# A change to a kernel

A Trainium2 kernel in raw Bass. Each change is traced through the code before it is run; then its result is given, and at the end why.

## The inputs

From the reference program:

~~~python
kernel_name = 'mk_xattn_ffn_d1_seqx_r4_b34ea5'
~~~

The reference program's inputs, by name, type and shape:

~~~text
x: float32 [8, 256, 256]
ctx_1024: float32 [8, 77, 256]
L0_xattn_ln_gamma: float32 [256]
L0_xattn_ln_beta: float32 [256]
L0_xattn_w_q: float32 [256, 1024]
L0_xattn_w_kv: float32 [256, 2048]
L0_xattn_w_out: float32 [1024, 256]
L0_xattn_b_out: float32 [256]
L0_xattn_gate: float32 [1]
L0_ffn_w_gate: int32 [768, 256]
L0_ffn_w_up: int32 [768, 256]
L0_ffn_w_down: int32 [256, 768]
~~~

## The kernel

This version passes the check below. Parts that the changes do not touch are left out, as marked.

~~~python
from contextlib import ExitStack
import concourse.bass as bass
from concourse import mybir
F32 = mybir.dt.float32
F32R = mybir.dt.float32r
I32 = mybir.dt.int32
ACT = mybir.ActivationFunctionType
ALU = mybir.AluOpType
AXIS_X = mybir.AxisListType.X
P = 128
BANK = 512
HEADS = 16
EPS = 1e-5
RSQRT_SEED = 0x5F3759DF
# ... lines 15 to 30 stand in the diff
                     w_gate, w_up, w_down, out):
    B, S, D = x.shape
    K = ctx_in.shape[1]
    INNER = w_q.shape[1]
    DH = INNER // HEADS
    HID = w_gate.shape[0]
    DC = D // P
    NT = S // P
    IC = INNER // P
    FC = HID // P
# ... lines 41 to 43 left out
    CR = B * K
    RC = (CR + P - 1) // P
    HALF = B // 2
    HC = HALF * K
# ... lines 48 to 52 left out
    WP = 4
    VS = 4
    LN_STEPS = 2 + 9
    X_STEPS = 4 + 12
    assert HB * K <= BANK and DC == 2 and NT == 2 and 2 * DH == P and RC == VS + 1 and K <= P
    x_dram = x.rearrange("b (t p) d -> p b t d", p=P)
    out_dram = out.rearrange("b (t p) d -> p b t d", p=P)
    ctx_rows = ctx_in.rearrange("b k d -> (b k) d")
    v_scratch = nc.dram_tensor("v_scratch", (CR, INNER), F32, kind="Internal").ap()
    whole, weights_in, parts_in, before_loop = ExitStack(), ExitStack(), ExitStack(), ExitStack()
    with whole:
        def sem(name):
            return whole.enter_context(nc.semaphore(name))
        def sb(name, shape, dt=F32, where=whole):
            return where.enter_context(nc.sbuf_tensor(name, shape, dt))
# ... lines 68 to 71 left out
        ident = sb("ident", [P, P])
        gamma = sb("gamma", [P, DC])
        beta = sb("beta", [P, DC])
        tgate = sb("tgate", [P, 1])
        bias = sb("bias", [P, D])
        consts = sb("consts", [P, 3, B * NT])
        mean1 = sb("mean1", [P, B * NT])
        rstd1 = sb("rstd1", [P, B * NT])
        largest = sb("largest", [P, 3])
        largest_row = sb("largest_row", [P, 1])
        largest_of_all = sb("largest_of_all", [1, 1])
        inexact = sb("inexact", [1, 1], I32)
        x_ln = sb("x_ln", [P, NT, D])
# ... lines 85 to 91 stand in the diff
            half1 = sb("half1", [P, B * NT], where=weights_in)
            tmp1 = sb("tmp1", [P, B * NT], where=weights_in)
        wg = sb("wg", [P, DC, HID], F32R)
        wu = sb("wu", [P, DC, HID], F32R)
        wd = sb("wd", [P, FC, D], F32R)
        with parts_in:
            ctx_raw = sb("ctx_raw", [P, RC, D], where=parts_in)
# ... lines 99 to 101 left out
            wq_raw = sb("wq_raw", [P, DC, INNER], where=parts_in)
        t_all = sb("t_all", [P, DC, B, HK])
        with before_loop:
# ... lines 105 to 108 left out
            wg_raw = sb("wg_raw", [P, FC, D], where=before_loop)
            wu_raw = sb("wu_raw", [P, FC, D], where=before_loop)
            wd_raw = sb("wd_raw", [P, DC, HID], where=before_loop)
# ... lines 112 to 118 left out
        probs = sb("probs", [P, NU, GK])
        top = sb("top", [P, NU, HG])
        total = sb("total", [P, NU, HG])
# ... lines 122 to 128 stand in the diff
        with ExitStack() as raw_read:
            wu_t = sb("wu_t", [P, DC, HID], where=raw_read)
            wd_t = sb("wd_t", [P, FC, D], where=raw_read)
# ... lines 132 to 148 left out
        ps = whole.enter_context(nc.psum_tensor("ps", [P, 8, BANK], F32))
        ps_s = ps[:, 0:4, :].rearrange("p (u r) n -> p u r n", u=2)
        ps_p = ps[:, 4:6, :]
# ... lines 152 to 159 stand in the diff
        s_wkh, s_wkl = sem("wk_hi_ready"), sem("wk_lo_ready")
        s_wvh, s_wvl = sem("wv_hi_ready"), sem("wv_lo_ready")
        s_woh, s_wol = sem("wo_hi_ready"), sem("wo_lo_ready")
        s_float = [sem(f"{n}_made_float") for n in ("wg", "wu", "wd")]
        s_large = [sem(f"largest_of_{n}") for n in ("wg", "wu", "wd")]
        s_row, s_rows = sem("largest_of_a_partition"), sem("largest_of_partitions_transposed")
        s_flag = sem("inexact_flag_step")
        s_wf = [sem(f"{n}_in_place") for n in ("wg", "wu", "wd")]
        s_tgate, s_bias = sem("tanh_gate_ready"), sem("bias_ready")
        s_stat, s_aggr, s_ln = sem("x_stats_done"), sem("x_aggr_done"), sem("x_norm_step")
        xln_in, xres_in, v_in, y_out = sem("xln_in"), sem("xres_in"), sem("v_in"), sem("y_out")
        scores_done, pt_done, pv_done = sem("scores_done"), sem("pt_done"), sem("pv_done")
        xt_done, x2t_done, gu_done = sem("xt_done"), sem("x2t_done"), sem("gu_done")
        down_done, proj_done = sem("down_done"), sem("proj_done")
        max_done, sub_done, sum_done, rec_done = sem("max_done"), sem("sub_done"), sem("sum_done"), sem("rec_done")
        olo_done, x2lo_done, gated, hid_done = sem("olo_done"), sem("x2lo_done"), sem("gated"), sem("hid_done")
        x1_done, stat_done, ln_step, x1hat_done = sem("x1_done"), sem("stat_done"), sem("ln_step"), sem("x1hat_done")
        aggr_done, spare_cleared = sem("aggr_done"), sem("spare_cleared")
        consts_set = sem("consts_set")
        xhat_done, y_done = sem("xhat_done"), sem("y_done")
        exp_done, pt_copied, ohi_done = sem("exp_done"), sem("pt_copied"), sem("ohi_done")
        thi_done, tanh_done, hhi_done = sem("thi_done"), sem("tanh_done"), sem("hhi_done")
        x2hi_done, xn_done, xnhi_done = sem("x2hi_done"), sem("xn_done"), sem("xnhi_done")
        probs_done, tlo_done, hlo_done = sem("probs_done"), sem("tlo_done"), sem("hlo_done")
        xres_biased, xnlo_done = sem("xres_biased"), sem("xnlo_done")
        shared = [n for n in PE_ORDER if n in ("X1T", "XT", "G0", "G1", "G2", "G3", "G4", "G5", "D0", "D1", "O0", "O1")]
        bank = {n: i % 2 for i, n in enumerate(shared)}
        def last_user(b, name):
            at = shared.index(name) - 2
# ... lines 189 to 205 left out
        def wait(eng, s, value):
            if isinstance(value, int) and value <= 0:
                return
            eng.wait_ge(s, value)
        jobs = [("ctx", r) for r in range(RC)]
        for step in "k0 k1 k2 w0 w1 k3 k4 w2 w3 k5 k6 k7".split():
            jobs += [("k" if step[0] == "k" else "wq", int(step[1:]))]
        jobs += [("t", i, n, c) for i in range(IC) for n in range(2) for c in range(DC)]
        first_t, last_t = jobs.index(("t", 0, 0, 0)), len(jobs) - 1
        first_v = len(jobs)
        jobs += [("v", r, n) for r in range(RC) for n in range(2)]
        last_v = len(jobs) - 1
# ... lines 218 to 221 left out
        other = 6 + 1 - bank["XT"]
        def banks_of(n):
# ... lines 224 to 226 left out
            if j[0] == "k":
                at = 2 * ((j[1] + 1) % 3)
                return [at, at + 1]
            if j[0] == "wq":
                return [6 + j[1] % 2]
            if j[0] == "t":
# ... lines 233 to 244 stand in the diff
        dve_jobs += [job_of(s) for s in DVE_START if job_of(s) is not None]
        dve_jobs += [copied_at[s] for s in DVE_ORDER if s in copied_at]
        by_act = {n: i + 1 for i, n in enumerate(act_jobs)}
        by_dve = {n: i + 1 for i, n in enumerate(dve_jobs)}
        holder, before = {}, []
# ... lines 250 to 252 left out
        def evacuated(eng, n):
            if n in by_act:
                eng.wait_ge(s_act, by_act[n])
            if n in by_dve:
                eng.wait_ge(s_dve, by_dve[n])
# ... lines 258 to 263 stand in the diff
            return ps[:, f, :] if last(b) else ps_m[:, bank[f"G{f}"], :]
        def rows(r):
            return min(P, CR - r * P)
        def psum_of(n):
# ... lines 268 to 270 left out
            if j[0] == "v":
                return ps[0:rows(j[1]), b, :]
            if j[0] == "k":
                return ps[:, b:b + 2, 0:HC]
# ... lines 275 to 284 stand in the diff
                return wu_t[:, :, j[1] * 2 * P:(j[1] + 1) * 2 * P]
            if j[0] == "wd":
                return wd_t[:, 2 * j[1]:2 * j[1] + 2, :]
# ... lines 288 to 299 left out
        def rsqrt(step, r, v, half, tmp):
            tt = nc.gpsimd.tensor_tensor
            n = v.shape[1]
            step(tt(half, v, consts[:, 1, 0:n], ALU.mult))
            step(nc.gpsimd.tensor_scalar(r.bitcast(I32), v.bitcast(I32), -0.5, RSQRT_SEED, ALU.mult, ALU.add))
            for _ in range(3):
                step(tt(tmp, r, r, ALU.mult))
                step(tt(tmp, tmp, half, ALU.mult))
                step(tt(tmp, tmp, consts[:, 2, 0:n], ALU.add))
                step(tt(r, tmp, r, ALU.mult))
        def start(order, stages):
            for name in order:
                part, fn, *args = stages.get(name, (None, None))
                if part == "start":
                    fn(*args)
                elif part == "next":
# ... lines 316 to 343 stand in the diff
            def load_res(b):
                if isinstance(b, int) and b == 0:
                    sp.wait_ge(s_job, last_v + 1)
                if isinstance(b, int) and b == 1:
                    sp.wait_ge(s_wf[0], 16)
# ... lines 349 to 357 stand in the diff
            def load_v(n):
# ... lines 359 to 397 stand in the diff
            mm = nc.tensor.matmul
            def job(n):
                j = jobs[n]
# ... lines 401 to 403 left out
                if n >= first_f:
                    claim(0, {m: s for s, m in stand_in.items()}[n])
                    pe.wait_ge(xn_done, DC)
                o = psum_of(n)
                if kind == "ctx":
                    m = rows(j[1])
                    for c in range(DC):
# ... lines 411 to 423 stand in the diff
                            ins = mm(o[:, n2, :], wk_lo[:, c, ws], ct_hi[:, c, cols], start=False, stop=c == DC - 1)
                if kind == "wq":
                    if j[1] == 0:
                        pe.wait_ge(s_in["wq"], 16)
# ... lines 428 to 454 left out
                if kind in ("wg", "wu", "wd"):
                    if j[1] == 0:
                        which = ("wg", "wu", "wd").index(kind)
                        pe.wait_ge(s_float[which], 1)
                        if which > 0:
                            pe.wait_ge(s_large[which - 1], 1)
                    for a in range(2):
                        for c in range(2):
# ... lines 463 to 466 left out
                            else:
                                raw = wg_raw if kind == "wg" else wu_raw
                                ins = nc.tensor.transpose(o[:, c, a * P:(a + 1) * P],
                                                          raw[:, 2 * j[1] + a, c * P:(c + 1) * P], ident[:])
                ins.then_inc(s_job, 1)
            def warm_up(at, times):
                for _ in range(times):
# ... lines 474 to 481 stand in the diff
            for n in range(first_v):
                job(n)
                if n == RC - 1:
                    warm_up(7, WARM_UP[1])
# ... lines 486 to 491 left out
            def scores(b, u):
                g, t = divmod(u, NT)
                if u == 0:
                    pe.wait_ge(xnhi_done, b + 1)
                    pe.wait_ge(xnlo_done, b + 1)
                if t == 0:
# ... lines 498 to 504 stand in the diff
                    cols = slice((g * HG + r * HB) * K, (g * HG + (r + 1) * HB) * K)
                    for c in range(DC):
                        mm(o, xn_hi[:, c, qs], t_hi[:, c, cols], start=c == 0, stop=False)
# ... lines 508 to 510 left out
            def transpose_probs(b, g, t):
# ... lines 512 to 516 left out
                for q in range(2):
                    m = 2 * t + q
                    if m < 2:
                        wait(pe, olo_done, NU * b + 2 * g + m - 1)
# ... lines 521 to 537 left out
                                     v[:, gh * DH:(gh + 1) * DH], pt[:, h, :], start=True, stop=True)
                    ins.then_inc(pv_done, 1)
            def transpose_x(n):
# ... lines 541 to 546 stand in the diff
                        ins = nc.tensor.transpose(ps_m[:, bank["XT"], c * Q + t * P:c * Q + (t + 1) * P],
                                                  x_hat[:, t, c * P:(c + 1) * P], ident[:])
# ... lines 549 to 577 left out
            def last_down(general):
                for f in range(FC):
                    pe.wait_ge(hlo_done, FC * (B - 1) + f + 1)
# ... lines 581 to 603 left out
            def project(b, t):
                if isinstance(b, int) and b == 0 and t == 0:
                    pe.wait_ge(s_wol, 1)
# ... lines 607 to 617 left out
            def stages_of(general):
                stages = {"X1T": ("ffn", transpose_x1), "XT": ("next", transpose_x)}
                for u in range(NU):
                    stages[f"S{u}"] = ("next" if u < HOISTED else "now", scores, u)
                    stages[f"T{u}"] = ("now", transpose_probs, u // NT, u % NT)
                for t in range(NT):
                    stages[f"V{t}"] = ("now", values, t)
                    stages[f"D{t}"] = ("ffn", down, t, general)
                    stages[f"O{t}"] = ("now", project, t)
                for f in range(FC):
                    stages[f"G{f}"] = ("ffn", gate_up, f, general)
                stages["job"], stages["fill"] = job, lambda name: job(stand_in[name])
# ... lines 630 to 649 stand in the diff
                    for part in parts(n):
                        ins = nc.scalar.copy(part[1], part[0])
# ... lines 652 to 658 stand in the diff
                act.wait_ge(s_wk[i], 16)
                nc.scalar.copy(wk_hi[:, :, cols], wk_raw[:, :, cols]).then_inc(s_wkh, 1)
            def wout_hi():
# ... lines 662 to 678 stand in the diff
            def copy_pt(b, g, t):
                for q in range(2):
                    m = 4 * g + 2 * t + q
                    act.wait_ge(pt_done, 8 * b + m + 1)
# ... lines 683 to 689 stand in the diff
                for i in range(2):
                    n = 2 * g + i
# ... lines 692 to 697 stand in the diff
                if isinstance(n, int) and n == 0:
                    act.wait_ge(s_job, last_t + 1)
                    act.wait_ge(s_dve, max(by_dve[m] for m in by_dve if m <= last_t))
                    act.wait_ge(s_act, max(by_act[m] for m in by_act if m <= last_t))
                if not (isinstance(n, int) and n == 0):
                    act.wait_ge(scores_done, NU * (n - 1) + NT * (g + 1))
                    act.wait_ge(tlo_done, 2 * (n - 1) + g + 1)
                nc.scalar.copy(t_hi[:, :, g * GK:(g + 1) * GK],
                               t_all[:, :, n, g * GK:(g + 1) * GK]).then_inc(thi_done, 1)
            def affine_x(n):
                act.wait_ge(xt_done, n + 1)
                if not (isinstance(n, int) and n == 0):
                    act.wait_ge(xnhi_done, n)
                    act.wait_ge(xnlo_done, n)
                for c in range(DC):
                    nc.scalar.activation(xn[:, c, :], ps_m[:, bank["XT"], c * Q:(c + 1) * Q], ACT.Identity,
                                         scale=gamma[:, c:c + 1], bias=beta[:, c:c + 1]).then_inc(xn_done, 1)
                act.wait_ge(xn_done, DC * (n + 1))
                if not (isinstance(n, int) and n == 0):
                    act.wait_ge(scores_done, NU * n)
                nc.scalar.copy(xn_hi[:], xn[:]).then_inc(xnhi_done, 1)
            def split_x2(b):
                act.wait_ge(x2t_done, b)
                nc.scalar.copy(x2_hi[:], ps_m[:, bank["X1T"], :].rearrange("p (c q) -> p c q", c=DC)).then_inc(x2hi_done, 1)
# ... lines 722 to 727 left out
            def split_h(b, f):
                act.wait_ge(hid_done, FC * (b - 1) + f + 1)
                nc.scalar.copy(h_hi[:, f, :], hid[:, f % 2, :]).then_inc(hhi_done, 1)
            stages = {"X1": ("ffn", split_x2), "X": ("next", affine_x),
                      "Ta": ("next", split_t, 0), "Tb": ("next", split_t, 1)}
            for u in range(NU):
                stages[f"E{u}"] = ("next" if u < HOISTED else "now", exponentials, u)
                stages[f"C{u}"] = ("now", copy_pt, u // NT, u % NT)
            for g in range(2):
                stages[f"O{g}"] = ("now", copy_o, g)
# ... lines 738 to 746 stand in the diff
            pool.wait_ge(s_ident0, 1)
            nc.gpsimd.affine_select(out=ident[:], in_=ident[:], compare_op=ALU.not_equal, fill=1.0,
# ... lines 749 to 756 left out
            pool.wait_ge(s_in["wv"], 16)
            nc.gpsimd.tensor_copy(wv_hi, wv_raw[:]).then_inc(s_wvh, 1)
            pool.wait_ge(s_wvh, 1)
            nc.gpsimd.tensor_tensor(wv_lo, wv_raw[:], wv_hi.bitcast(F32), ALU.subtract).then_inc(s_wvl, 1)
            steps = [0]
# ... lines 762 to 777 stand in the diff
            def normalise(b, u):
                pool.wait_ge(rec_done, NU * b + u + 1)
                p = probs[:, u, :].rearrange("p (h k) -> p h k", k=K)
                nc.gpsimd.tensor_tensor(p, p, total[:, u, :].unsqueeze(2).to_broadcast([P, HG, K]),
                                        ALU.mult).then_inc(probs_done, 1)
# ... lines 783 to 794 left out
            def bias_x(b):
                if isinstance(b, int) and b == 0:
                    pool.wait_ge(s_bias, 1)
                pool.wait_ge(xres_in, 16 * (b + 1))
                nc.gpsimd.tensor_tensor(residual_of(b), residual_of(b), bias[:].unsqueeze(1).to_broadcast([P, NT, D]),
                                        ALU.add).then_inc(xres_biased, 1)
            stages = {"Ta": ("next", split_t, 0), "Tb": ("next", split_t, 1), "B": ("now", bias_x),
                      "X": ("next", split_xn)}
            for u in range(NU):
# ... lines 804 to 812 stand in the diff
                dve.wait_ge(s_job, n + 1)
                if n < first_t:
                    dve.wait_ge(s_act, by_act[n])
                    for psum, hi, lo in parts(n):
# ... lines 817 to 840 stand in the diff
                nc.vector.tensor_reduce(largest[:, i:i + 1], raw[:].rearrange("p a b -> p (a b)"), AXIS_X, ALU.max,
                                        apply_absolute_value=True).then_inc(s_large[i], 1)
            def largest_of_partition():
                for s in s_large:
                    dve.wait_ge(s, 1)
# ... lines 846 to 866 stand in the diff
                if not (isinstance(b, int) and b == 0):
                    dve.wait_ge(sub_done, NU * (b - 1) + u + 1)
                nc.vector.reduce_max(top[:, u, :].rearrange("p (r h) -> p r h", r=2), s, AXIS_X).then_inc(max_done, 1)
# ... lines 870 to 876 left out
            def sums(b, u):
# ... lines 878 to 880 left out
                nc.vector.reduce_sum(total[:, u, :], probs[:, u, :].rearrange("p (h k) -> p h k", k=K),
                                     AXIS_X).then_inc(sum_done, 1)
                dve.wait_ge(sum_done, NU * b + u + 1)
                nc.vector.reciprocal(total[:, u, :], total[:, u, :]).then_inc(rec_done, 1)
            def split_o(b, g):
                for i in range(2):
                    n = 2 * g + i
                    dve.wait_ge(ohi_done, NU * b + n + 1)
                    if n == 0:
                        wait(dve, proj_done, NT * b)
                        if isinstance(b, int) and b == 0:
                            dve.wait_ge(s_wol, 1)
                    nc.vector.tensor_tensor(o_lo[:, 2 * n:2 * n + 2, :],
                                            ps_p[:, i, :].rearrange("p (i q) -> p i q", i=2),
                                            o_hi[:, 2 * n:2 * n + 2, :].bitcast(F32), ALU.subtract).then_inc(olo_done, 1)
            def split_x2(b):
                dve.wait_ge(x2hi_done, b)
                nc.vector.tensor_tensor(x2_lo[:], ps_m[:, bank["X1T"], :].rearrange("p (c q) -> p c q", c=DC),
                                        x2_hi[:].bitcast(F32), ALU.subtract).then_inc(x2lo_done, 1)
            def hidden(b, f):
# ... lines 901 to 904 left out
                nc.vector.scalar_tensor_tensor(hid[:, f % 2, :], tanh_g[:, f % 2, :], 1.0,
                                               gate_up_psum(b, f)[:, 0:Q], ALU.add, ALU.mult).then_inc(gated, 1)
                dve.wait_ge(gated, n + 1)
# ... lines 908 to 915 stand in the diff
                for t in range(NT):
                    col = NT * n + t
                    at = slice(col, col + 1) if isinstance(n, int) else bass.ds(col, 1)
                    nc.vector.tensor_scalar(x_hat[:, t, :], x_ln[:, t, :], mean1[:, at], rstd1[:, at],
                                            ALU.subtract, ALU.mult).then_inc(xhat_done, 1)
            def result(b, t):
                dve.wait_ge(down_done, NT * (b - 1) + t + 1)
                x1 = residual_of(b, 1)[:, t, :]
                nc.vector.scalar_tensor_tensor(x1, ps_m[:, bank[f"D{t}"], 0:D], 0.5 * QUANT ** 3, x1, ALU.mult, ALU.add).then_inc(y_done, 1)
            def residual(b, t):
# ... lines 926 to 929 left out
                nc.vector.scalar_tensor_tensor(x1, ps_m[:, bank[f"O{t}"], 0:D], tgate[:, 0:1], x1,
                                               ALU.mult, ALU.add).then_inc(x1_done, 1)
                dve.wait_ge(x1_done, NT * b + t + 1)
                nc.vector.bn_stats(stats[:, t, :], x1).then_inc(stat_done, 1)
            def aggregate(b):
                dve.wait_ge(stat_done, NT * (b + 1))
                nc.vector.memset(spare[:], 0.0).then_inc(spare_cleared, 1)
                for t in range(NT):
                    nc.vector.bn_aggr(mv[:, t, :], stats[:, t, :]).then_inc(aggr_done, 1)
                norm_scale(b)
            def norm_scale(b):
                dve.wait_ge(aggr_done, NT * (b + 1))
                done = [LN_STEPS * b]
                def step(ins):
                    done[0] += 1
                    ins.then_inc(ln_step, 1)
                    if done[0] < LN_STEPS * (b + 1):
                        dve.wait_ge(ln_step, done[0])
# ... lines 948 to 955 left out
            def normalise_x1(b):
                dve.wait_ge(ln_step, LN_STEPS * (b + 1))
                for t in range(NT):
                    nc.vector.tensor_scalar(x1_hat[:, t, :], residual_of(b, 1)[:, t, :], mv[:, t, 0:1], rstd[:, t:t + 1],
                                            ALU.subtract, ALU.mult).then_inc(x1hat_done, 1)
# ... lines 961 to 965 left out
            for t in range(NT):
                stages[f"O{t}"] = ("now", split_o, t)
                stages[f"Y{t}"] = ("ffn", result, t)
# ... lines 969 to 983 stand in the diff
    import numpy as np
    import concourse.bacc as bacc
    from concourse.bass_utils import run_bass_kernel_spmd
    nc = bacc.Bacc("TRN2", target_bir_lowering=False, num_devices=1)
    arrays, args = {}, []
    for name in _INS:
        a = np.ascontiguousarray(inputs[name])
        arrays[f"in_{name}"] = a
        args.append(nc.dram_tensor(f"in_{name}", a.shape, mybir.dt.from_np(a.dtype), kind="ExternalInput").ap())
    shape = arrays["in_x"].shape
    args.append(nc.dram_tensor("out", shape, F32, kind="ExternalOutput").ap())
# ... lines 995 to 997 left out
~~~

## The check

Each version is built for the chip and then run in the instruction-level simulator with its race detector on. The run must end, and the outputs must be finite and agree with the reference within bounds. A version can fail by a data race, a semaphore race, a deadlock, NaN or inf, wrong values, a read of memory that it has not written, or a refusal by the build. The simulator fills memory that was never written with NaN and refuses most reads of bytes that still belong to an earlier tile.

## Change 1, to the kernel above

~~~diff
--- before.py
+++ after.py
@@ -15,16 +15,18 @@
 HOISTED = 2
 PE_ORDER = "T0 S2 T1 X1T S3 V0 XT G0 G1 T2 G2 S0 T3 G3 G4 V1 G5 S1 O0 O1 D0 D1".split()
 DVE_ORDER = "LN1 M2 LN Z2 X1 M3 O0 H0 Z3 H1 H2 M0 H3 H4 O1 H5 M1 Z0 Z1 R0 R1 AG Y0 Y1".split()
-ACT_ORDER = "Ta C0 C1 X1 E2 O0 X t0 E3 Tb t1 h0 t2 C2 h1 C3 t3 h2 E0 t4 O1 h3 t5 h4 h5 E1".split()
-POOL_ORDER = "P2 Ta X P3 h0 B h1 h2 h3 Tb h4 h5 P0 P1".split()
+ACT_ORDER = "Ta C0 C1 X1 E2 O0 X WO t0 E3 Tb t1 h0 t2 C2 h1 C3 t3 h2 E0 t4 O1 h3 t5 h4 h5 E1".split()
+POOL_ORDER = "P2 Ta X P3 h0 B WO h1 h2 h3 Tb h4 h5 P0 P1 XS2".split()
 SP_ORDER = "LN RES V OUT".split()
-PE_START = "v0 v2 v1 XT v3 v4 v5 FL S0 v6 S1 v7 v8 v9".split()
-ACT_START = "Ta X v3 v2 v1 v5 v4 Tb v6 E0 E1 WO".split()
-DVE_START = "F0 LN v0 F2 B0 F1 B2 B1 BC BR M0 M1 Z0 v7 v8 v9 Z1".split()
-POOL_START = "XS Ta X Tb P0 P1 WO".split()
-ACT_TS = "1 3 4 6 7".split()
-WARM_UP = (8, 12, 18, 6)
-STATS_PER_JOB = 2
+PE_START = "v0 XT v1 v2 v3 S0 v4 S1 v5 v6 v7 v8 v9 FL".split()
+ACT_START = "Ta X v0 v1 v2 v3 Tb v4 E0 v5 TG E1 v6 v7 v8 v9".split()
+DVE_START = "LN B0 B1 B2 BC M0 s4 M1 Z0 Z1 s5 s6 s7 BR BI".split()
+POOL_START = "XS F0 F1 F2 Ta X Tb P0 P1".split()
+ACT_TS = "1 3 5 6 8 10 12 13 15".split()
+STATS_AFTER = "k2 w0 w1 k3 k4 w2 t2 t3".split()
+V_BANKS = (4, 5, None, 2, 3, 4, 5, None, 4, 5)
+FIRST_X = 4
+WARM_UP = (8, 4, 18, 6)
 EXACT = 4096.0
 QUANT = 1.0 / 127.0
 def xattn_ffn_kernel(nc, x, ctx_in, ln_gamma, ln_beta, w_q, w_kv, w_out, b_out, gate,
@@ -85,7 +87,9 @@
         x_hat = sb("x_hat", [P, NT, D])
         with weights_in:
             wv_raw = sb("wv_raw", [P, DC, INNER], where=weights_in)
-            wqt_hi = sb("wqt_hi", [P, IC, D], F32R, where=weights_in)
+            with ExitStack() as until_t:
+                wqt_hi = sb("wqt_hi", [P, IC, D], F32R, where=until_t)
+            wo_raw = sb("wo_raw", [P, IC, D], where=weights_in)
             stats1 = sb("stats1", [P, 2, 6], where=weights_in)
             mv1 = sb("mv1", [P, B * NT, 2], where=weights_in)
             var1 = sb("var1", [P, B * NT], where=weights_in)
@@ -122,7 +126,7 @@
         v = sb("v", [K, INNER])
         with ExitStack() as after_t:
             v_out = sb("v_out", [P, VS, INNER], where=after_t)
-            wo_raw = sb("wo_raw", [P, IC, D], where=after_t)
+            x_rooms = sb("x_rooms", [P, 4 * NT, D], where=after_t)
         pt = sb("pt", [K, HG, Q])
         o_hi = sb("o_hi", [P, IC, Q], F32R)
         o_lo = sb("o_lo", [P, IC, Q], F32R)
@@ -152,8 +156,8 @@
         ps_m = ps[:, 6:8, :]
         s_in = {n: sem(f"in_{n}") for n in "ctx wq wv wo wg wu wd small".split()}
         s_wk = [sem(f"in_wk_{i}") for i in range(WP)]
-        s_xs = [sem(f"x_for_stats_{i}") for i in range(2)]
-        s_vfirst, s_vrest = sem("v_first_rows_stored"), sem("v_other_rows_stored")
+        s_xs = [sem(f"x_for_stats_{i}") for i in range(4)]
+        s_vrow = [sem(f"v_rows_{r}_stored") for r in range(RC)]
         s_ident0, s_ident = sem("ident_zeroed"), sem("ident_ready")
         s_job = sem("job_done")
         s_act, s_dve = sem("job_copied_by_act"), sem("job_copied_by_dve")
@@ -233,12 +237,13 @@
                 at = 2 * ((n - first_t) % 4)
                 return [at, at + 1]
             if j[0] == "v":
-                return [(4, 5, other)[(n - first_v) % 3]]
+                at = V_BANKS[n - first_v]
+                return [other if at is None else at]
             return [6 + bank[{m: n for n, m in stand_in.items()}[n]]]
         def job_of(token):
             if token[0] == "v":
                 return first_v + int(token[1:])
-        act_t = {first_t + i for i in range(4 * IC) if str(i % 8) in ACT_TS}
+        act_t = {first_t + i for i in range(4 * IC) if str(i % 16) in ACT_TS}
         both = [n for n in range(first_t)]
         act_jobs = both + sorted(act_t) + [job_of(s) for s in ACT_START if job_of(s) is not None]
         dve_jobs = both + [n for n in range(first_t, first_v) if n not in act_t]
@@ -258,6 +263,8 @@
         turn_parity = [0]
         def residual_of(b, ago=0):
             return stream[:, (turn_parity[0] + ago) % 2]
+        def x_room(b):
+            return x_ln[:] if b == 0 else x_rooms[:, (b - 1) % 4 * NT:((b - 1) % 4 + 1) * NT, :]
         def last(b):
             return isinstance(b, int) and b == B
         def gate_up_psum(b, f):
@@ -275,10 +282,12 @@
             if j[0] == "t":
                 return ps[:, b:b + 2, 0:HC].rearrange("p e (b k) -> p e b k", k=K)
             return ps[:, b, :].rearrange("p (c r) -> p c r", c=2)
+        def v_slot(r):
+            return r if r < VS else VS - 2
         def target(n):
             j = jobs[n]
             if j[0] == "v":
-                return v_out[0:rows(j[1]), j[1] % VS, j[2] * BANK:(j[2] + 1) * BANK]
+                return v_out[0:rows(j[1]), v_slot(j[1]), j[2] * BANK:(j[2] + 1) * BANK]
             if j[0] == "wg":
                 return wg_t[:, :, j[1] * 2 * P:(j[1] + 1) * 2 * P]
             if j[0] == "wu":
@@ -316,28 +325,35 @@
                     fn(0, *args)
                 else:
                     stages["job"](job_of(name))
-        def batches(eng, order, stages):
-            def body(b, now=True, ffn=True, nxt=True, parity=1):
-                turn_parity[0] = b % 2 if isinstance(b, int) else parity
-                for name in order:
-                    part, fn, *args = stages[name]
-                    if part == "now" and now:
-                        fn(b, *args)
-                    if part == "ffn" and ffn:
-                        fn(b, *args)
-                    if part == "ffn" and not ffn and "fill" in stages:
-                        stages["fill"](name)
-                    if part == "next" and nxt:
-                        fn(b + 1, *args)
-            body(0, ffn=False)
+        def body(order, stages, b, now=True, ffn=True, nxt=True):
+            turn_parity[0] = b % 2
+            for name in order:
+                part, fn, *args = stages[name]
+                if part == "first" and b == 0:
+                    fn(*args)
+                if part == "now" and now:
+                    fn(b, *args)
+                if part == "ffn" and ffn:
+                    fn(b, *args)
+                if part == "ffn" and not ffn and "fill" in stages:
+                    stages["fill"](name)
+                if part == "next" and nxt:
+                    fn(b + 1, *args)
+        def first_round(order, stages):
+            body(order, stages, 0, ffn=False)
+        def other_rounds(order, stages):
             for b in range(1, B - 1):
-                body(b)
-            body(B - 1, nxt=False)
-            body(B, now=False, nxt=False)
+                body(order, stages, b)
+            body(order, stages, B - 1, nxt=False)
+            body(order, stages, B, now=False, nxt=False)
         block = whole.enter_context(nc.Block())
         @block.sync
         def _(sp):
             def weights_in_place(i):
+                if i == 1:
+                    sp.wait_ge(s_wol, 1)
+                if i == 2:
+                    sp.wait_ge(s_ln, 2 * X_STEPS)
                 for f in range(FC // 2):
                     evacuated(sp, first_f + i * FC // 2 + f)
                 sp.dma_start((wg, wu, wd)[i][:].bitcast(F32), (wg_t, wu_t, wd_t)[i][:]).then_inc(s_wf[i], 16)
@@ -349,9 +365,10 @@
                 if not (isinstance(b, int) and b < 2):
                     sp.wait_ge(y_out, 16 * (b - 1))
                 sp.dma_start(residual_of(b), x_dram[:, b]).then_inc(xres_in, 16)
-            def load_ln(n):
-                wait(sp, xhat_done, NT * n)
-                sp.dma_start(x_ln[:], x_dram[:, n]).then_inc(xln_in, 16)
+            def load_ln(n, early=False):
+                if early or n != 1:
+                    sp.wait_ge(xhat_done, NT * n)
+                    sp.dma_start(x_ln[:], x_dram[:, n]).then_inc(xln_in, 16)
             def store(b):
                 sp.wait_ge(y_done, NT * b)
                 sp.dma_start(out_dram[:, b - 1], residual_of(b, 1)).then_inc(y_out, 16)
@@ -359,39 +376,54 @@
                 if isinstance(n, int) and n == 1:
                     weights_in_place(0)
                     weights_in_place(1)
-                    sp.wait_ge(s_vrest, 16 * (RC - 1))
+                    for s in s_vrow:
+                        sp.wait_ge(s, 16)
                 wait(sp, pv_done, NU * n)
                 sp.dma_start(v[:], v_scratch.rearrange("(b k) n -> b k n", k=K)[n]).then_inc(v_in, 16)
                 if isinstance(n, int) and n == 1:
                     weights_in_place(2)
-            sp.dma_start(ctx_raw[:, 0:RC - 1, :],
-                         ctx_rows[0:(RC - 1) * P, :].rearrange("(r p) d -> p r d", p=P)).then_inc(s_in["ctx"], 16)
-            sp.dma_start(ctx_raw[0:rows(RC - 1), RC - 1, :], ctx_rows[(RC - 1) * P:CR, :]).then_inc(s_in["ctx"], 16)
             w_kv_rows = w_kv.rearrange("(c p) n -> p c n", p=P)
             for i in range(WP):
                 cols = slice(i * INNER // WP, (i + 1) * INNER // WP)
                 sp.dma_start(wk_raw[:, :, cols], w_kv_rows[:, :, cols]).then_inc(s_wk[i], 16)
                 if i == 0:
-                    sp.dma_start(wq_raw[:], w_q.rearrange("(c p) n -> p c n", p=P)).then_inc(s_in["wq"], 16)
+                    sp.dma_start(ctx_raw[:, 0:RC - 1, :],
+                                 ctx_rows[0:(RC - 1) * P, :].rearrange("(r p) d -> p r d", p=P)).then_inc(s_in["ctx"], 16)
+                    sp.dma_start(ctx_raw[0:rows(RC - 1), RC - 1, :], ctx_rows[(RC - 1) * P:CR, :]).then_inc(s_in["ctx"], 16)
+            sp.dma_start(wq_raw[:], w_q.rearrange("(c p) n -> p c n", p=P)).then_inc(s_in["wq"], 16)
+            def load_room(b):
+                sp.dma_start(x_room(b), x_dram[:, b]).then_inc(s_xs[(b - 1) % 4], 16)
+            sp.dma_start(x_ln[:], x_dram[:, 0]).then_inc(xln_in, 16)
+            for b in range(1, FIRST_X):
+                load_room(b)
             sp.dma_start(wv_raw[:], w_kv_rows[:, :, INNER:2 * INNER]).then_inc(s_in["wv"], 16)
             for name, raw, w in (("wg", wg_raw, w_gate), ("wu", wu_raw, w_up), ("wd", wd_raw, w_down)):
                 sp.dma_start(raw[:].bitcast(I32), w.rearrange("(r p) n -> p r n", p=P)).then_inc(s_in[name], 16)
-            for b in range(B - 1, -1, -1):
-                if b < B - 2:
-                    sp.wait_ge(s_stat, NT * (B - 2 - b))
-                sp.dma_start((x_hat if b % 2 else x_ln)[:], x_dram[:, b]).then_inc(xln_in if b == 0 else s_xs[b % 2], 16)
+            load_room(4)
+            sp.dma_start(gamma[:], ln_gamma.rearrange("(c p) -> p c", p=P),
+                          allow_slow_non_contiguous=True).then_inc(s_in["small"], 16)
+            sp.dma_start(beta[:], ln_beta.rearrange("(c p) -> p c", p=P),
+                          allow_slow_non_contiguous=True).then_inc(s_in["small"], 16)
+            sp.dma_start(tgate[:], gate.rearrange("(a n) -> a n", a=1).to_broadcast([P, 1])).then_inc(s_in["small"], 16)
+            sp.dma_start(bias[:], b_out.rearrange("(a n) -> a n", a=1).to_broadcast([P, D])).then_inc(s_in["small"], 16)
+            for b in range(5, B):
+                sp.wait_ge(s_stat, NT * (b - 3))
+                load_room(b)
             sp.wait_ge(s_job, last_t + 1)
             sp.dma_start(wo_raw[:], w_out.rearrange("(i p) n -> p i n", p=P)).then_inc(s_in["wo"], 16)
+            load_ln(1, early=True)
             for r in range(RC):
                 for n in range(2):
                     evacuated(sp, first_v + 2 * r + n)
                 sp.dma_start(v_scratch[r * P:r * P + rows(r), :],
-                             v_out[0:rows(r), r % VS, :]).then_inc(s_vfirst if r == 0 else s_vrest, 16)
+                             v_out[0:rows(r), v_slot(r), :]).then_inc(s_vrow[r], 16)
                 if r == 1:
-                    sp.wait_ge(s_vfirst, 16)
+                    sp.wait_ge(s_vrow[0], 16)
                     load_v(0)
-            batches(sp, SP_ORDER, {"RES": ("now", load_res), "LN": ("next", load_ln),
-                                   "OUT": ("ffn", store), "V": ("next", load_v)})
+            stages = {"RES": ("now", load_res), "LN": ("next", load_ln),
+                      "OUT": ("ffn", store), "V": ("next", load_v)}
+            first_round(SP_ORDER, stages)
+            other_rounds(SP_ORDER, stages)
             sp.wait_ge(y_out, 16 * B)
         @block.tensor
         def _(pe):
@@ -411,13 +443,13 @@
                         ins = nc.tensor.transpose(o[:, c, :], ctx_raw[0:m, j[1], c * P:(c + 1) * P], ident[0:m, 0:m])
                 if kind == "k":
                     i = j[1]
-                    if i == 0:
-                        evacuated(pe, RC - 1)
                     if i % (IC // WP) == 0:
                         pe.wait_ge(s_wkl, i // (IC // WP) + 1)
                     ws = slice(i * P, (i + 1) * P)
                     for n2 in range(2):
                         cols = slice(n2 * HC, (n2 + 1) * HC)
+                        if i == 0:
+                            evacuated(pe, (HC - 1) // P if n2 == 0 else RC - 1)
                         for c in range(DC):
                             mm(o[:, n2, :], wk_hi[:, c, ws], ct_hi[:, c, cols], start=c == 0, stop=False)
                             mm(o[:, n2, :], wk_hi[:, c, ws], ct_lo[:, c, cols], start=False, stop=False)
@@ -474,8 +506,8 @@
                     mm(ps[:, at, 0:P], ident[:], ident[:], start=True, stop=True)
             def transpose_largest():
                 pe.wait_ge(s_row, 1)
-                evacuated(pe, last_t - 2)
-                nc.tensor.transpose(ps[0:1, 3, 0:P], largest_row[:], ident[:]).then_inc(s_rows, 1)
+                pe.wait_ge(xn_done, DC)
+                nc.tensor.transpose(ps_m[0:1, bank["XT"], 0:P], largest_row[:], ident[:]).then_inc(s_rows, 1)
             pe.wait_ge(s_ident, 1)
             warm_up(7, WARM_UP[0])
             pe.wait_ge(s_in["ctx"], 32)
@@ -498,7 +530,9 @@
                     pe.wait_ge(tlo_done, 2 * b + g + 1)
                 wait(pe, sub_done, NU * b + u - 1)
                 if isinstance(b, int) and b == 0 and u == 1:
-                    pe.wait_ge(s_flag, 1)
+                    for n in range(first_v, last_v + 1):
+                        if V_BANKS[n - first_v] in (2, 3):
+                            evacuated(pe, n)
                 qs = slice(t * P, (t + 1) * P)
                 for r in range(2):
                     o = ps_s[:, u % 2, r, 0:BK]
@@ -541,6 +575,8 @@
                 pe.wait_ge(xhat_done, NT * (n + 1))
                 if isinstance(n, int) and n == 0:
                     evacuated(pe, last_t)
+                if isinstance(n, int) and n == 1:
+                    pe.wait_ge(s_flag, 1)
                 claim(n - 1, "XT")
                 for c in range(DC):
                     for t in range(NT):
@@ -630,20 +666,15 @@
                 stages["FL"] = ("start", transpose_largest)
                 return stages
             start(PE_START, stages_of(False))
+            first_round(PE_ORDER, stages_of(False))
             pe.wait_ge(s_flag, 2)
             inexact_here = pe.value_load(inexact[0:1, 0:1])
             with pe.If(inexact_here > 0):
-                batches(pe, PE_ORDER, stages_of(True))
+                other_rounds(PE_ORDER, stages_of(True))
             with pe.Else():
-                batches(pe, PE_ORDER, stages_of(False))
+                other_rounds(PE_ORDER, stages_of(False))
         @block.scalar
         def _(act):
-            act.dma_start(gamma[:], ln_gamma.rearrange("(c p) -> p c", p=P),
-                          allow_slow_non_contiguous=True).then_inc(s_in["small"], 16)
-            act.dma_start(beta[:], ln_beta.rearrange("(c p) -> p c", p=P),
-                          allow_slow_non_contiguous=True).then_inc(s_in["small"], 16)
-            act.dma_start(tgate[:], gate.rearrange("(a n) -> a n", a=1).to_broadcast([P, 1])).then_inc(s_in["small"], 16)
-            act.dma_start(bias[:], b_out.rearrange("(a n) -> a n", a=1).to_broadcast([P, D])).then_inc(s_in["small"], 16)
             def copy(n):
                 act.wait_ge(s_job, n + 1)
                 if n < first_t:
@@ -652,7 +683,7 @@
                     ins.then_inc(s_act, 1)
                 else:
                     if jobs[n][0] == "v" and jobs[n][1] == VS:
-                        act.wait_ge(s_vfirst, 16)
+                        act.wait_ge(s_vrow[v_slot(VS)], 16)
                     nc.scalar.copy(target(n), psum_of(n)).then_inc(s_act, 1)
             def wk_part(i):
                 cols = slice(i * INNER // WP, (i + 1) * INNER // WP)
@@ -662,17 +693,18 @@
                 act.wait_ge(s_in["wo"], 16)
                 act.wait_ge(s_job, last_v + 1)
                 nc.scalar.copy(wo_hi[:], wo_raw[:]).then_inc(s_woh, 1)
+            wk_part(0)
             for n in act_jobs:
                 if n < first_v:
                     copy(n)
                 if jobs[n] == ("ctx", RC - 1):
-                    for i in range(WP // 2):
+                    for i in range(1, WP // 2):
                         wk_part(i)
                 if jobs[n][0] == "k" and jobs[n][1] < WP // 2:
                     wk_part(jobs[n][1] + WP // 2)
-                if n == first_t - 1:
-                    act.wait_ge(s_in["small"], 64)
-                    nc.scalar.activation(tgate[:], tgate[:], ACT.Tanh).then_inc(s_tgate, 1)
+            def tanh_of_gate():
+                act.wait_ge(s_in["small"], 64)
+                nc.scalar.activation(tgate[:], tgate[:], ACT.Tanh).then_inc(s_tgate, 1)
             def exponentials(b, u):
                 act.wait_ge(sub_done, NU * b + u + 1)
                 nc.scalar.activation(probs[:, u, :], probs[:, u, :], ACT.Exp, scale=SCALE).then_inc(exp_done, 1)
@@ -683,7 +715,9 @@
                     if t == 0 and q == 0:
                         wait(act, pv_done, NU * b + 2 * g)
                         if isinstance(b, int) and b == 0 and g == 0:
-                            act.wait_ge(s_vrest, 16 * (RC - 1))
+                            for row in range(RC):
+                                if v_slot(row) < 2:
+                                    act.wait_ge(s_vrow[row], 16)
                     nc.scalar.copy(pt[:, q * HB:(q + 1) * HB, t * P:(t + 1) * P],
                                    ps_p[0:K, m % 2, :].rearrange("k (h q) -> k h q", h=HB)).then_inc(pt_copied, 1)
             def copy_o(b, g):
@@ -692,6 +726,10 @@
                     act.wait_ge(pv_done, NU * b + n + 1)
                     if n == 0:
                         wait(act, proj_done, NT * b)
+                        if isinstance(b, int) and b == 0:
+                            for row in range(RC):
+                                if v_slot(row) >= 2:
+                                    act.wait_ge(s_vrow[row], 16)
                     nc.scalar.copy(o_hi[:, 2 * n:2 * n + 2, :],
                                    ps_p[:, i, :].rearrange("p (i q) -> p i q", i=2)).then_inc(ohi_done, 1)
             def split_t(n, g):
@@ -738,9 +776,10 @@
             for f in range(FC):
                 stages[f"t{f}"] = ("ffn", tanh, f)
                 stages[f"h{f}"] = ("ffn", split_h, f)
-            stages["job"], stages["WO"] = copy, ("start", wout_hi)
+            stages["job"], stages["WO"], stages["TG"] = copy, ("first", wout_hi), ("start", tanh_of_gate)
             start(ACT_START, stages)
-            batches(act, ACT_ORDER, stages)
+            first_round(ACT_ORDER, stages)
+            other_rounds(ACT_ORDER, stages)
         @block.gpsimd
         def _(pool):
             nc.gpsimd.memset(ident[:], 0.0).then_inc(s_ident0, 1)
@@ -762,16 +801,20 @@
             def step(ins):
                 steps[0] += 1
                 ins.then_inc(s_ln, 1)
-                if steps[0] < X_STEPS:
+                if steps[0] % X_STEPS > 0:
                     pool.wait_ge(s_ln, steps[0])
-            def x_scales():
+            def x_scales(first, end):
                 pool.wait_ge(consts_set, 3)
-                pool.wait_ge(s_aggr, B * NT)
-                tt = nc.gpsimd.tensor_tensor
-                step(nc.gpsimd.tensor_copy(mean1[:], mv1[:, :, 0]))
-                step(nc.gpsimd.tensor_scalar(var1[:], mv1[:, :, 1], 1.0 + EPS, EPS * EPS, ALU.mult, ALU.add))
-                rsqrt(step, rstd1[:], var1[:], half1[:], tmp1[:])
-                assert steps[0] == X_STEPS
+                pool.wait_ge(s_aggr, NT * end)
+                at = slice(NT * first, NT * end)
+                step(nc.gpsimd.tensor_copy(mean1[:, at], mv1[:, at, 0]))
+                step(nc.gpsimd.tensor_scalar(var1[:, at], mv1[:, at, 1], 1.0 + EPS, EPS * EPS, ALU.mult, ALU.add))
+                rsqrt(step, rstd1[:, at], var1[:, at], half1[:, at], tmp1[:, at])
+                assert steps[0] % X_STEPS == 0
+            def to_float(i):
+                name, raw = (("wg", wg_raw), ("wu", wu_raw), ("wd", wd_raw))[i]
+                pool.wait_ge(s_in[name], 16)
+                nc.gpsimd.tensor_copy(raw[:], raw[:].bitcast(I32)).then_inc(s_float[i], 1)
             def wout_lo():
                 pool.wait_ge(s_woh, 1)
                 nc.gpsimd.tensor_tensor(wo_lo[:], wo_raw[:], wo_hi[:].bitcast(F32), ALU.subtract).then_inc(s_wol, 1)
@@ -804,9 +847,13 @@
                 stages[f"P{u}"] = ("next" if u < HOISTED else "now", normalise, u)
             for f in range(FC):
                 stages[f"h{f}"] = ("ffn", split_h, f)
-            stages["XS"], stages["WO"] = ("start", x_scales), ("start", wout_lo)
+            stages["XS"], stages["XS2"] = ("start", x_scales, 0, FIRST_X), ("first", x_scales, FIRST_X, B)
+            stages["WO"] = ("first", wout_lo)
+            for i in range(3):
+                stages[f"F{i}"] = ("start", to_float, i)
             start(POOL_START, stages)
-            batches(pool, POOL_ORDER, stages)
+            first_round(POOL_ORDER, stages)
+            other_rounds(POOL_ORDER, stages)
         @block.vector
         def _(dve):
             def copy(n):
@@ -817,24 +864,24 @@
                         ins = nc.vector.tensor_tensor(lo, psum, hi.bitcast(F32), ALU.subtract)
                     ins.then_inc(s_dve, 1)
                 else:
-                    if jobs[n][0] == "v" and jobs[n][1] == VS:
-                        dve.wait_ge(s_vfirst, 16)
                     nc.vector.tensor_copy(target(n), psum_of(n)).then_inc(s_dve, 1)
             def stat(i):
-                b, t = B - 1 - i // NT, i % NT
+                b, t = i // NT, i % NT
                 if b == 0:
                     dve.wait_ge(xln_in, 16)
                 else:
-                    dve.wait_ge(s_xs[b % 2], 16 * ((B - b - 1) // 2 + 1))
+                    dve.wait_ge(s_xs[(b - 1) % 4], 16 * ((b - 1) // 4 + 1))
                 if i >= 2:
                     dve.wait_ge(s_aggr, i - 1)
-                nc.vector.bn_stats(stats1[:, i % 2, :], (x_hat if b % 2 else x_ln)[:, t, :]).then_inc(s_stat, 1)
+                nc.vector.bn_stats(stats1[:, i % 2, :], x_room(b)[:, t, :]).then_inc(s_stat, 1)
                 dve.wait_ge(s_stat, i + 1)
-                nc.vector.bn_aggr(mv1[:, NT * b + t, :], stats1[:, i % 2, :]).then_inc(s_aggr, 1)
-            def to_float(i):
-                name, raw = (("wg", wg_raw), ("wu", wu_raw), ("wd", wd_raw))[i]
-                dve.wait_ge(s_in[name], 16)
-                nc.vector.tensor_copy(raw[:], raw[:].bitcast(I32)).then_inc(s_float[i], 1)
+                nc.vector.bn_aggr(mv1[:, i, :], stats1[:, i % 2, :]).then_inc(s_aggr, 1)
+            def stats_of(b):
+                for t in range(NT):
+                    stat(NT * b + t)
+            def gated_bias():
+                dve.wait_ge(s_tgate, 1)
+                nc.vector.tensor_scalar(bias[:], bias[:], tgate[:, 0:1], None, ALU.mult).then_inc(s_bias, 1)
             def largest_weight(i):
                 dve.wait_ge(s_float[i], 1)
                 raw = (wg_raw, wu_raw, wd_raw)[i]
@@ -846,21 +893,15 @@
                 nc.vector.reduce_max(largest_row[:], largest[:], AXIS_X).then_inc(s_row, 1)
             def exactness():
                 dve.wait_ge(s_rows, 1)
-                nc.vector.reduce_max(largest_of_all[:], ps[0:1, 3, 0:P], AXIS_X).then_inc(s_flag, 1)
+                nc.vector.reduce_max(largest_of_all[:], ps_m[0:1, bank["XT"], 0:P], AXIS_X).then_inc(s_flag, 1)
                 dve.wait_ge(s_flag, 1)
                 nc.vector.tensor_scalar(inexact[:], largest_of_all[:], EXACT, None, ALU.is_gt).then_inc(s_flag, 1)
-            stats_at = 0
             for n in dve_jobs:
                 if n < first_v:
                     copy(n)
-                if first_t <= n < first_v:
-                    for _ in range(STATS_PER_JOB):
-                        if stats_at < B * NT:
-                            stat(stats_at)
-                            stats_at += 1
-                if n == first_t - 1:
-                    dve.wait_ge(s_tgate, 1)
-                    nc.vector.tensor_scalar(bias[:], bias[:], tgate[:, 0:1], None, ALU.mult).then_inc(s_bias, 1)
+                    name = jobs[n][0][0] + str(jobs[n][1]) if n < first_t else f"t{dve_jobs.index(n) - first_t}"
+                    if name in STATS_AFTER:
+                        stat(STATS_AFTER.index(name))
             def maxima(b, u):
                 dve.wait_ge(scores_done, NU * b + u + 1)
                 s = ps_s[:, u % 2, :, 0:BK].rearrange("p r (h k) -> p r h k", k=K)
@@ -908,8 +949,8 @@
                 nc.vector.tensor_tensor(hid[:, f % 2, :], hid[:, f % 2, :], gate_up_psum(b, f)[:, Q:2 * Q],
                                         ALU.mult).then_inc(hid_done, 1)
             def normalise_x(n):
-                if isinstance(n, int) and n == 0:
-                    dve.wait_ge(s_ln, X_STEPS)
+                if n in (0, FIRST_X):
+                    dve.wait_ge(s_ln, X_STEPS if n == 0 else 2 * X_STEPS)
                 dve.wait_ge(xln_in, 16 * (n + 1))
                 if not (isinstance(n, int) and n == 0):
                     dve.wait_ge(xt_done, n)
@@ -969,15 +1010,17 @@
                 stages[f"R{t}"] = ("now", residual, t)
             for f in range(FC):
                 stages[f"H{f}"] = ("ffn", hidden, f)
-            for i in range(3):
-                stages[f"F{i}"] = ("start", to_float, i)
+            for b in range(FIRST_X, B):
+                stages[f"s{b}"] = ("start", stats_of, b)
+            stages["BI"] = ("start", gated_bias)
             stages["job"] = copy
             for i in range(3):
                 stages[f"B{i}"] = ("start", largest_weight, i)
             stages["BC"], stages["BR"] = ("start", largest_of_partition), ("start", exactness)
             stages["fill"] = lambda name: copy(copied_at[name]) if name in copied_at else None
             start(DVE_START, stages)
-            batches(dve, DVE_ORDER, stages)
+            first_round(DVE_ORDER, stages)
+            other_rounds(DVE_ORDER, stages)
 _INS = ["x", "ctx_1024", "L0_xattn_ln_gamma", "L0_xattn_ln_beta", "L0_xattn_w_q", "L0_xattn_w_kv",
         "L0_xattn_w_out", "L0_xattn_b_out", "L0_xattn_gate", "L0_ffn_w_gate", "L0_ffn_w_up", "L0_ffn_w_down"]
 def kernel(**inputs):
~~~

### Trace

**Step 1. The diff in order.**
- Order strings: WO moves into the first round, XS2 is new, F0–F2 move to Pool, all v copies go to ACT, and V_BANKS and STATS_AFTER are new.
- SBUF: `wo_raw` follows `until_t`, so it takes `wqt_hi`'s place. `x_rooms` takes `wo_raw`'s old place in `after_t`.
- Semaphores: four `s_xs`, one `s_vrow` per v row.
- v banks, ACT_TS modulo 16, `x_room`, `v_slot`.
- `batches` splits into `first_round` and `other_rounds`. The PE branch moves behind the first round.
- SP: new waits in `weights_in_place`, early `load_ln(1)`, a new load order, the small loads.
- PE: ctx waits per half, FL in the XT bank, S1 waits for banks 2 and 3, XT(1) waits for `s_flag`.
- ACT: `wk_part(0)` first, TG, waits on `s_vrow`.
- Pool: `x_scales` in two parts, `to_float`.
- DVE: `stat` counts upward, `gated_bias`, `normalise_x` waits at 0 and 4.

**Step 2. Shapes.** Stages s4 to s7 fit B = 8. RC = 5 gives K from 65 to 80. FC = 6, IC = 8, D = 256. `v_out` is 16 KiB and `x_rooms` is 8 KiB, equal to the `wo_raw` it replaces, so growth is small.

**Step 3. weights_in against wg, wu, wd.** `wv_raw` lies at 0–8 KiB, `wo_raw` at 8–16 KiB, and the statistics above 16 KiB. wg covers 0–6, wu 6–12 and wd 12–18 KiB. Can the wu store hit a live `wo_raw`? `if i == 1: sp.wait_ge(s_wol, 1)` follows the last reader, Pool's subtraction, which itself waits on `s_woh`. wd also covers `mv1` and `tmp1`; `sp.wait_ge(s_ln, 2 * X_STEPS)` = 32 covers both parts of `x_scales`. The `wo_raw` load waits for `s_job` at last_t + 1, after the t matmuls that use `wqt_hi`.

**Step 4. after_t against pt, o_hi, o_lo.** Slots 0 and 1 of `v_out` lie under `pt`, slots 2 and 3 under `o_hi`, and `x_rooms` under `o_lo`. Row 4 uses slot 2. `copy_pt` waits for rows 0 and 1, and `copy_o` waits for rows 2, 3 and 4. `o_lo` is written by DVE, which itself read all the rooms with completion waits in s4 to s7.

**Step 5. x_rooms against earlier buffers.** This place also lies over memory of `before_loop`, and rooms 0–2 are now loaded near the start, where `wo_raw` waited for last_t. Does a k or t operand live there? Lines 105 to 108 and 112 to 118, which set those addresses, are left out. The name `after_t` makes this the riskiest spot, but the printed lines do not fix the overlap.

**Step 6. x statistics.** STATS_AFTER has eight names in job order: k2 w0 w1 k3 k4 w2 t2 t3, giving stats 0 to 7, batches 0 to 3. b = 3 waits `s_xs[2]` ≥ 16. b = 4 waits `s_xs[3]` ≥ 16. b = 5 reuses room 0 after `s_stat` ≥ 4 (stats of batches 0 and 1) and is awaited at 32. b = 7 reuses room 2 after `s_stat` ≥ 8. Each earlier DMA on the same semaphore was awaited by the stats that release the room, so no increments mix.

**Step 7. x_scales.** The first part waits `s_aggr` ≥ 8 and takes 16 steps. The second waits for 16 and writes columns 8 to 15. No wait on `s_ln` stands on Pool between step 16 and 17, but the columns are disjoint. DVE waits 16 at n = 0 and 32 at n = 4; the rounds use Python integers, so both tests work.

**Step 8. PSUM.** The v banks are 4 5 6 2 3 4 5 6 4 5, and `other` = 6 because XT is in bank 7. XT(0) waits for `evacuated(pe, last_t)`; i = 31 gives 15, an ACT copy. FL writes bank 7 after `xn_done` ≥ 2, so ACT has finished reading it. DVE reads it and raises `s_flag`, and XT(1) waits for that. S0 writes banks 0 and 1. S1 writes 2 and 3 after v3 and v4 are evacuated. T0 needs v8 and v9 out of banks 4 and 5; the opening lines of `transpose_probs` are left out. All v copies are now on one in-order counter, so any wait for last_v covers them all.

**Step 9. Removed DVE wait.** DVE lost its slot wait for row VS. Every v job is in ACT_START, where `act.wait_ge(s_vrow[v_slot(VS)], 16)` protects slot 2.

**Step 10. Start deadlock.** ACT's v8 needs row 2 stored; SP gets there after v4 and v5 and the load of v(0), none of which needs v8. DVE M0 needs S0, whose operands come from ACT X, Ta, Tb and Pool. Tb stands after v3 in ACT while PE issues v3 before S0. E1 needs S1, which needs v4 copied, and ACT copies v4 before E0. BR needs FL, after v9; DVE owes v9 nothing by then, since Z1 is past.

**Step 11. First round deadlock.** DVE O0 waits `s_wol`. That needs Pool WO after B, and ACT WO after X(1). X(1) needs XT(1), issued after V0, which needs DVE LN(1), placed before O0. `load_ln(1, early=True)` supplies `x_ln` after `xhat_done` ≥ 2. B needs BI (in DVE's start) and RES(0), issued by SP before V. SP then waits on `s_wol`, and only later on `s_ln` = 32 from XS2, after v(1) is issued. XS2 comes after P1, which needs nothing behind that SP wait. No cycle appears.

**Step 12. Tanh and bias.** TG waits for all four small loads (64) and BI waits on `s_tgate`. `to_float` on Pool is in place in SBUF and the first fill of each weight waits on `s_float`. The operands are legal for Pool.

**Step 13. PE branch.** The first round runs `stages_of(False)`. Its ffn parts are fills, so the general flag plays no part before `pe.wait_ge(s_flag, 2)`.

**Step 14. Weighing.** Waits move consistently with each relocated buffer, and no cycle or mixed count was found. The riskiest access is the early DMA into `x_rooms`. Its later overlap is closed by the DVE stats before `o_lo`; its earlier overlap stays open behind left-out lines, and would be a data race if real. The forecast is a pass, with that reservation.

Verdict before the run: it passes the check (chance of passing: 60 in 100).

### Result

The version failed with a data race.

~~~text
RaceCondition: Single-core race (core 0)
READ(beta) without proper synchronization with prior op WRITE(beta) that updates in_small to 32, but this READ only waited on in_small >= 0. The prior op is SDMA packets on HWDGE queue of SP (qSPDynamicHW) engines 0,1,2,3,4,5,6,7,8,9,10,11,12,13,14,15 (#17 on engine 0).
Prior Instruction I-69 :  SP DMACopy out=[dt.float32@beta_set:[[2, 128], [1, 2], [1, 1]]] in=[dt.float32@in_L0_xattn_ln_beta_set:[[1, 128], [128, 2], [1, 1]]] queue=qSPDynamicHW mode=Copy oob_is_err=True cce_op=AluOpType.bypass single_packet=False ant_dge_precooked=True  update:S[in_small]+=16
Current Instruction I-4961 : ACT Activation wait:S[xt_done]>=1 out=[dt.float32@xn_set:[[512, 128], [1, 256]]] in=[dt.float32@ps_set+3584:[[4096, 128], [1, 256]], dt.float32@beta_set:[[2, 128], [1, 1]], dt.float32@gamma_set:[[2, 128], [1, 1]], 0] func=ActivationFunctionType.Identity  update:S[xn_done]++1
~~~

## Trying a fix

The message shows ACT's instruction I-4961 reading `beta` with `in_small` counted only to 0; SP's load I-69 raises it to 32. Before the change, ACT waited for 64 during its copies, ahead of `affine_x(0)`. Now `tanh_of_gate` holds that wait, and ACT_START puts `TG` after `X`. `gamma` is equally exposed. A wait for 64 in `affine_x(0)` covers both without moving the tanh; 32 could mix parts of four loads sharing one semaphore.

Step 11 misses another fault, a cycle: DVE's `O0` waits for `s_wol`; Pool's `WO` raises it but stands after `P3`; `P3` needs `rec_done` at 4, from DVE's `Z3`, placed after `O0`. Pool's `WO` must precede `P3`; its place after `X` keeps it in the first round.

~~~diff
--- before.py
+++ after.py
@@ -17,5 +17,5 @@
 DVE_ORDER = "LN1 M2 LN Z2 X1 M3 O0 H0 Z3 H1 H2 M0 H3 H4 O1 H5 M1 Z0 Z1 R0 R1 AG Y0 Y1".split()
 ACT_ORDER = "Ta C0 C1 X1 E2 O0 X WO t0 E3 Tb t1 h0 t2 C2 h1 C3 t3 h2 E0 t4 O1 h3 t5 h4 h5 E1".split()
-POOL_ORDER = "P2 Ta X P3 h0 B WO h1 h2 h3 Tb h4 h5 P0 P1 XS2".split()
+POOL_ORDER = "P2 Ta X WO P3 h0 B h1 h2 h3 Tb h4 h5 P0 P1 XS2".split()
 SP_ORDER = "LN RES V OUT".split()
 PE_START = "v0 XT v1 v2 v3 S0 v4 S1 v5 v6 v7 v8 v9 FL".split()
@@ -744,4 +744,6 @@
                                t_all[:, :, n, g * GK:(g + 1) * GK]).then_inc(thi_done, 1)
             def affine_x(n):
+                if isinstance(n, int) and n == 0:
+                    act.wait_ge(s_in["small"], 64)
                 act.wait_ge(xt_done, n + 1)
                 if not (isinstance(n, int) and n == 0):
~~~

All four small loads are issued by SP before its first wait, so the new ACT wait can be met. With `WO` before `P3`, Pool needs only ACT's `X` and `WO`, which need XT(1) and DVE's `LN`, all ahead of `O0`. No space total or count changes. The remaining risk is an overlap or claim in left-out lines after X(0), where the failed run stopped; a pass is the likelier outcome. Chance of passing: 77 in 100.

The patched version passed the check.

The pass confirms both edits together; neither was run alone, no message showed the cycle, and nothing ran on a chip. That `Z3` runs `sums` rests on left-out lines. Pool's `WO` "must precede `P3`" only while `split_o` keeps `dve.wait_ge(s_wol, 1)`. Dropping that wait is another place to break the cycle: by the trace's layout `wo_raw` no longer lies under `o_lo`. "needs only" omits `P2`'s `Z2`, which also stands ahead of `O0`. The patch cures; `P3` now waits behind `WO`.

## Why change 1 failed

The rule for the race comes from the code and the Trainium skill's DMA page: only the full completion increment shows that a DMA has landed. Before the change, `if n == first_t - 1:` held that wait ahead of everything in ACT_START. A run on a chip could go wrong: a late beta or gamma load would give wrong `xn`. Whether one arrives late in practice was not tried.

The second rule is that a wait must not need an instruction behind itself, by way of other engines. Before, `WO` ended both ACT_START and POOL_START, ahead of each engine's first round.

The trace in hindsight. Step 12 stopped short: "TG waits for all four small loads (64) and BI waits on `s_tgate`." The sentence is true, but the step followed the wait only to tanh and the bias and did not ask whether another ACT read had relied on it. Step 1 did not list the removed `n == first_t - 1` block, and no step visited `affine_x`'s reads of gamma and beta.

Step 11 placed Pool's WO "after B" but compared it with nothing that stands before B. P3 does, and following its wait would have led to a DVE stage behind O0. "No cycle appears" was therefore false on the printed orders, with Z3 likely the `sums` stage.

Step 14's "Waits move consistently with each relocated buffer" looked only at buffers that moved: gamma and beta kept their places while their wait moved, and `split_o` kept its wait on `s_wol` after `wo_raw` had moved. The step named `x_rooms` as the riskiest access; the patched version passes with that access as it was. Step 10 also names Tb among the sources of S0's operands. S0 is in group 0 and waits only for `2 * b + g + 1` = 1 on `tlo_done`, so it needs Ta and not Tb; the slip does not affect the verdict. The bank and count arithmetic in steps 6 to 8 holds on recount.

To carry over. When a block with a semaphore wait moves later on its engine, list every access that relied on it, on that engine between the old and the new place or on another engine through a later signal, and check that some chain of waits still orders each one after what the wait counted, which for a DMA is the full count. When a producer moves later, check everything now in front of it for a need of its own waiters or of anything behind them.
